# Start-up of phase 1: group 0 layer-norm statistics and normalisation split into two halves, with the Wk load and the group 1 statistics moved in the order

A Trainium2 kernel in raw Bass, reviewed for correctness before it was run.

## The reference

~~~python
import numpy as np
import jax
import jax.numpy as jnp
def _softmax(x, axis=-1):
    return jax.nn.softmax(x, axis=axis)
def _gelu(x):
    return jax.nn.gelu(x, approximate=True)
def _silu(x):
    return jax.nn.silu(x)
def _sigmoid(x):
    return jax.nn.sigmoid(x)
def _layernorm(x, axis=-1, eps=1e-05):
    m = jnp.mean(x, axis=axis, keepdims=True)
    v = jnp.var(x, axis=axis, keepdims=True)
    return (x - m) / jnp.sqrt(v + eps)
def _scatter_add(tgt, idx, src, axis=0):
    return tgt.at[idx].add(src)
def _segment_sum(src, seg, n):
    return jax.ops.segment_sum(src, seg, n)
kernel_name = 'mk_gps_d1_gnn_r8_305a37'
def setup_inputs(seed: int=0):
    np.random.seed(seed)
    _w = jnp.asarray
    def _rec_inputs():
        import jax
        import jax.numpy as jnp
        _gk = jax.random.key(seed)
        x = -0.0003713 + 1 * jax.random.normal(jax.random.fold_in(_gk, 1), (12500, 256), jnp.float32)
        src = jax.random.randint(jax.random.fold_in(_gk, 2), (200000,), 0, 12500, jnp.int32)
        dst = jnp.minimum((12500 * jax.random.uniform(jax.random.fold_in(_gk, 3), (200000,)) ** 2.0).astype(jnp.int32), 99999)
        _o = jnp.argsort(dst, stable=True)
        src = src[_o]
        dst = dst[_o]
        return (x, src, dst)
    x, src, dst = _rec_inputs()
    def _L0_gnn_setup():
        import jax, jax.numpy as jnp
        import numpy as np
        N, IN_CH, HEADS, OUT_CH, E = (6250, 256, 4, 64, 100000)
        key = jax.random.key(seed)
        k1, k2, k3, k4, k5 = jax.random.split(key, 5)
        x = jax.random.normal(k1, (N, IN_CH), dtype=jnp.float32)
        edge_index = jax.random.randint(k2, (2, E), 0, N, dtype=jnp.int64)
        bw = float(np.sqrt(6.0 / (IN_CH + HEADS * OUT_CH)))
        ba = float(np.sqrt(6.0 / (HEADS + OUT_CH)))
        weight = jax.random.uniform(k3, (IN_CH, HEADS * OUT_CH), jnp.float32, -bw, bw)
        attn_l = jax.random.uniform(k4, (HEADS, OUT_CH), jnp.float32, -ba, ba)
        attn_r = jax.random.uniform(k5, (HEADS, OUT_CH), jnp.float32, -ba, ba)
        return {'x': x, 'edge_index': edge_index, 'weight': weight, 'attn_l': attn_l, 'attn_r': attn_r}
    _L0_gnn_all = _L0_gnn_setup()
    _L0_gnn_in = {k: v for k, v in _L0_gnn_all.items() if k in ('weight', 'attn_l', 'attn_r')}
    del _L0_gnn_all
    def _L0_mix_setup():
        import jax, jax.numpy as jnp
        import numpy as np
        NHEAD = 8
        ATT_EPS = 1e-06
        LN_EPS = 1e-05
        def _layernorm(x, g, b):
            mu = jnp.mean(x, axis=-1, keepdims=True)
            var = jnp.mean(jnp.square(x - mu), axis=-1, keepdims=True)
            return (x - mu) * jax.lax.rsqrt(var + LN_EPS) * g + b
        key = jax.random.key(seed)
        ks = jax.random.split(key, 7)
        N, L, C = (4, 2048, 256)
        s = 1.0 / np.sqrt(C)
        return {'x': jax.random.normal(ks[0], (N, L, C), jnp.float32), 'Wq': jax.random.normal(ks[1], (C, C), jnp.float32) * s, 'Wk': jax.random.normal(ks[2], (C, C), jnp.float32) * s, 'Wv': jax.random.normal(ks[3], (C, C), jnp.float32) * s, 'Wm': jax.random.normal(ks[4], (C, C), jnp.float32) * s, 'W1': jax.random.normal(ks[5], (2 * C, 2 * C), jnp.float32) * (1.0 / np.sqrt(2 * C)), 'W2': jax.random.normal(ks[6], (2 * C, C), jnp.float32) * (1.0 / np.sqrt(2 * C)), 'g1': jnp.ones((C,), jnp.float32), 'b1': jnp.zeros((C,), jnp.float32), 'g2': jnp.ones((C,), jnp.float32), 'b2': jnp.zeros((C,), jnp.float32)}
    _L0_mix_all = _L0_mix_setup()
    _L0_mix_in = {k: v for k, v in _L0_mix_all.items() if k in ('Wq', 'Wk', 'Wv', 'Wm', 'W1', 'W2', 'g1', 'b1', 'g2', 'b2')}
    del _L0_mix_all
    def _L0_ffn_setup():
        import jax, jax.numpy as jnp
        import numpy as np
        B, A = (512, 8)
        IN, OUT = (256, 256)
        SH1, SH2 = (256, 128)
        EH1, EH2 = (128, 64)
        E, TOPK = (4, 2)
        def _shared_mlp(x, W1, b1, W2, b2, W3, b3):
            h = jax.nn.relu(x @ W1 + b1)
            h = jax.nn.relu(h @ W2 + b2)
            return h @ W3 + b3
        def _experts_mlp(x, eW1, eb1, eW2, eb2, eW3, eb3):
            h = jax.nn.relu(jnp.einsum('baf,efh->ebah', x, eW1) + eb1[:, None, None, :])
            h = jax.nn.relu(jnp.einsum('ebah,ehg->ebag', h, eW2) + eb2[:, None, None, :])
            o = jnp.einsum('ebag,ego->ebao', h, eW3) + eb3[:, None, None, :]
            return jnp.moveaxis(o, 0, -1)
        key = jax.random.key(seed)
        ks = jax.random.split(key, 16)
        s = 0.05
        return {'x': jax.random.normal(ks[0], (B, A, IN), jnp.float32), 'sW1': jax.random.normal(ks[1], (IN, SH1), jnp.float32) * s, 'sb1': jnp.zeros((SH1,), jnp.float32), 'sW2': jax.random.normal(ks[2], (SH1, SH2), jnp.float32) * s, 'sb2': jnp.zeros((SH2,), jnp.float32), 'sW3': jax.random.normal(ks[3], (SH2, OUT), jnp.float32) * s, 'sb3': jnp.zeros((OUT,), jnp.float32), 'eW1': jax.random.normal(ks[4], (E, IN, EH1), jnp.float32) * s, 'eb1': jnp.zeros((E, EH1), jnp.float32), 'eW2': jax.random.normal(ks[5], (E, EH1, EH2), jnp.float32) * s, 'eb2': jnp.zeros((E, EH2), jnp.float32), 'eW3': jax.random.normal(ks[6], (E, EH2, OUT), jnp.float32) * s, 'eb3': jnp.zeros((E, OUT), jnp.float32), 'gW': jax.random.normal(ks[7], (IN, E), jnp.float32) * s, 'gb': jnp.zeros((E,), jnp.float32)}
    _L0_ffn_all = _L0_ffn_setup()
    _L0_ffn_in = {k: v for k, v in _L0_ffn_all.items() if k in ('sW1', 'sb1', 'sW2', 'sb2', 'sW3', 'sb3', 'eW1', 'eb1', 'eW2', 'eb2', 'eW3', 'eb3', 'gW', 'gb')}
    del _L0_ffn_all
    return {'x': x, 'src': src, 'dst': dst, 'L0_gnn_weight': _L0_gnn_in['weight'], 'L0_gnn_attn_l': _L0_gnn_in['attn_l'], 'L0_gnn_attn_r': _L0_gnn_in['attn_r'], 'L0_mix_Wq': _L0_mix_in['Wq'], 'L0_mix_Wk': _L0_mix_in['Wk'], 'L0_mix_Wv': _L0_mix_in['Wv'], 'L0_mix_Wm': _L0_mix_in['Wm'], 'L0_mix_W1': _L0_mix_in['W1'], 'L0_mix_W2': _L0_mix_in['W2'], 'L0_mix_g1': _L0_mix_in['g1'], 'L0_mix_b1': _L0_mix_in['b1'], 'L0_mix_g2': _L0_mix_in['g2'], 'L0_mix_b2': _L0_mix_in['b2'], 'L0_ffn_sW1': _L0_ffn_in['sW1'], 'L0_ffn_sb1': _L0_ffn_in['sb1'], 'L0_ffn_sW2': _L0_ffn_in['sW2'], 'L0_ffn_sb2': _L0_ffn_in['sb2'], 'L0_ffn_sW3': _L0_ffn_in['sW3'], 'L0_ffn_sb3': _L0_ffn_in['sb3'], 'L0_ffn_eW1': _L0_ffn_in['eW1'], 'L0_ffn_eb1': _L0_ffn_in['eb1'], 'L0_ffn_eW2': _L0_ffn_in['eW2'], 'L0_ffn_eb2': _L0_ffn_in['eb2'], 'L0_ffn_eW3': _L0_ffn_in['eW3'], 'L0_ffn_eb3': _L0_ffn_in['eb3'], 'L0_ffn_gW': _L0_ffn_in['gW'], 'L0_ffn_gb': _L0_ffn_in['gb']}
def reference(x, src, dst, L0_gnn_weight, L0_gnn_attn_l, L0_gnn_attn_r, L0_mix_Wq, L0_mix_Wk, L0_mix_Wv, L0_mix_Wm, L0_mix_W1, L0_mix_W2, L0_mix_g1, L0_mix_b1, L0_mix_g2, L0_mix_b2, L0_ffn_sW1, L0_ffn_sb1, L0_ffn_sW2, L0_ffn_sb2, L0_ffn_sW3, L0_ffn_sb3, L0_ffn_eW1, L0_ffn_eb1, L0_ffn_eW2, L0_ffn_eb2, L0_ffn_eW3, L0_ffn_eb3, L0_ffn_gW, L0_ffn_gb):
    import jax
    import jax.numpy as jnp
    def _L0_gnn_ref(x, edge_index, weight, attn_l, attn_r):
        import jax, jax.numpy as jnp
        import numpy as np
        N, IN_CH, HEADS, OUT_CH, E = (6250, 256, 4, 64, 100000)
        heads, out_ch = attn_l.shape
        n = x.shape[0]
        xt = jnp.matmul(x, weight).reshape(-1, heads, out_ch)
        row, col = (edge_index[0], edge_index[1])
        alpha_l = jnp.einsum('ehd,hd->eh', xt[row], attn_l)
        alpha_r = jnp.einsum('ehd,hd->eh', xt[col], attn_r)
        alpha = jax.nn.softmax(jax.nn.leaky_relu(alpha_l + alpha_r, 0.01), axis=1)
        tmp = jnp.einsum('nh,nhd->nd', alpha[:n], xt[col[:n]])
        out = jnp.broadcast_to(tmp[:, None, :], (n, heads, out_ch))
        return out.reshape(n, heads * out_ch)
    def _L0_mix_ref(x, Wq, Wk, Wv, Wm, W1, W2, g1, b1, g2, b2):
        import jax, jax.numpy as jnp
        import numpy as np
        NHEAD = 8
        ATT_EPS = 1e-06
        LN_EPS = 1e-05
        def _layernorm(x, g, b):
            mu = jnp.mean(x, axis=-1, keepdims=True)
            var = jnp.mean(jnp.square(x - mu), axis=-1, keepdims=True)
            return (x - mu) * jax.lax.rsqrt(var + LN_EPS) * g + b
        N, L, C = x.shape
        H = NHEAD
        D = C // H
        q = (x @ Wq).reshape(N, L, H, D)
        k = (x @ Wk).reshape(N, L, H, D)
        v = (x @ Wv).reshape(N, L, H, D)
        Q = jax.nn.elu(q) + 1.0
        K = jax.nn.elu(k) + 1.0
        v = v / L
        KV = jnp.einsum('nshd,nshv->nhdv', K, v)
        Z = 1.0 / (jnp.einsum('nlhd,nhd->nlh', Q, K.sum(axis=1)) + ATT_EPS)
        msg = jnp.einsum('nlhd,nhdv,nlh->nlhv', Q, KV, Z) * L
        msg = msg.reshape(N, L, C) @ Wm
        msg = _layernorm(msg, g1, b1)
        h = jnp.concatenate([x, msg], axis=-1) @ W1
        h = jax.nn.relu(h) @ W2
        msg = _layernorm(h, g2, b2)
        return x + msg
    def _L0_ffn_ref(x, sW1, sb1, sW2, sb2, sW3, sb3, eW1, eb1, eW2, eb2, eW3, eb3, gW, gb):
        import jax, jax.numpy as jnp
        import numpy as np
        B, A = (512, 8)
        IN, OUT = (256, 256)
        SH1, SH2 = (256, 128)
        EH1, EH2 = (128, 64)
        E, TOPK = (4, 2)
        def _shared_mlp(x, W1, b1, W2, b2, W3, b3):
            h = jax.nn.relu(x @ W1 + b1)
            h = jax.nn.relu(h @ W2 + b2)
            return h @ W3 + b3
        def _experts_mlp(x, eW1, eb1, eW2, eb2, eW3, eb3):
            h = jax.nn.relu(jnp.einsum('baf,efh->ebah', x, eW1) + eb1[:, None, None, :])
            h = jax.nn.relu(jnp.einsum('ebah,ehg->ebag', h, eW2) + eb2[:, None, None, :])
            o = jnp.einsum('ebag,ego->ebao', h, eW3) + eb3[:, None, None, :]
            return jnp.moveaxis(o, 0, -1)
        all_out = _experts_mlp(x, eW1, eb1, eW2, eb2, eW3, eb3)
        shared = _shared_mlp(x, sW1, sb1, sW2, sb2, sW3, sb3)
        gates = jax.nn.softmax(x @ gW + gb, axis=-1)
        topv, topi = jax.lax.top_k(gates, TOPK)
        topw = jax.nn.softmax(topv, axis=-1)
        sel = jnp.take_along_axis(all_out, topi[:, :, None, :], axis=-1)
        gated = jnp.sum(sel * topw[:, :, None, :], axis=-1)
        return shared + gated
    edge_index = jnp.stack([src, dst])
    xn = _layernorm(x, axis=-1)
    x = x + _L0_gnn_ref(xn, edge_index, L0_gnn_weight, L0_gnn_attn_l, L0_gnn_attn_r) + _L0_mix_ref(xn[None], L0_mix_Wq, L0_mix_Wk, L0_mix_Wv, L0_mix_Wm, L0_mix_W1, L0_mix_W2, L0_mix_g1, L0_mix_b1, L0_mix_g2, L0_mix_b2)[0]
    x = x + _L0_ffn_ref(_layernorm(x, axis=-1)[None], L0_ffn_sW1, L0_ffn_sb1, L0_ffn_sW2, L0_ffn_sb2, L0_ffn_sW3, L0_ffn_sb3, L0_ffn_eW1, L0_ffn_eb1, L0_ffn_eW2, L0_ffn_eb2, L0_ffn_eW3, L0_ffn_eb3, L0_ffn_gW, L0_ffn_gb)[0]
    return x
_drawn_inputs = setup_inputs
def setup_inputs(seed=0):
    import zlib
    import numpy as np
    out = dict(_drawn_inputs(seed))
    spreads = {'L0_mix_g1': (1.0, 0.2),
     'L0_mix_b1': (0.0, 0.1),
     'L0_mix_g2': (1.0, 0.2),
     'L0_mix_b2': (0.0, 0.1),
     'L0_ffn_sb1': (0.0, 0.8),
     'L0_ffn_sb2': (0.0, 0.445),
     'L0_ffn_sb3': (0.0, 0.1),
     'L0_ffn_eb1': (0.0, 0.8),
     'L0_ffn_eb2': (0.0, 0.8),
     'L0_ffn_eb3': (0.0, 0.286),
     'L0_ffn_gb': (0.0, 0.8)}
    factors = {'L0_ffn_eW1': 3.066, 'L0_ffn_eW2': 2.679}
    for name, (base, spread) in spreads.items():
        noise = np.random.default_rng([zlib.crc32(name.encode()), seed]).standard_normal(out[name].shape)
        drawn = base * np.exp(spread * noise) if base else spread * noise
        out[name] = jnp.asarray(drawn.astype(out[name].dtype))
    for name, factor in factors.items():
        out[name] = (out[name] * factor).astype(out[name].dtype)
    return out
~~~

## The kernel before

This version passed the check below.

Parts that the change does not touch are left out, as marked.

~~~python
import math
from contextlib import ExitStack
import concourse.bass as bass
from concourse import mybir
F32 = mybir.dt.float32
F32R = mybir.dt.float32r
I32 = mybir.dt.int32
ALU = mybir.AluOpType
ACT = mybir.ActivationFunctionType
AXX = mybir.AxisListType.X
N_NODES = 12500
C = 256
HEADS, HEAD_CH = 4, 64
MIX_HEADS, MIX_CH = 8, 32
EXPERTS, TOPK = 4, 2
LN_EPS, ATT_EPS = 1e-5, 1e-6
P = 128
R = 128
T = 4
GR = R * T
NG = -(-N_NODES // GR)
LAST_T = 2
LAST_R = (N_NODES - (NG - 1) * GR) // LAST_T
LAST_AT = (NG - 1) * GR
CK = C // P
BANK = 512
LINE, HALF_LINE = 64, 32
MOVING, HELD = 0, 1
XT_W = C + HEADS
XA_W = XT_W + HEADS
KX_W = C + 2
XA_PITCH = KX_PITCH = 288
QUAD = 32
PARTS = (0, 8, 16)
E1_BANKS, Q_BANK, MT2_BANK = (4, 6, 7, 1), 2, 2
LAST_E1, LAST_OUT, S2_BANK = (6, 2, 3, 4), (6, 7, 2, 3), 7
END_E1, END_OUT, END_LOGITS, END_LOGITS_AT = (1, 5, 3, 6), (0, 1), 4, 2 * P
W_AT, W_TOTAL = {}, 0
for _name, _chunks, _cols in (("Wq", 2, 256), ("W1", 4, 512), ("W2", 4, 256), ("sW1", 2, 256), ("sW2", 2, 128),
                              ("sW3", 1, 256), ("eW1", 8, 128), ("eW3", 2, 256)):
    W_AT[_name] = (W_TOTAL, _cols)
    W_TOTAL += _chunks * _cols
SEMAPHORES = (
    "base", "den", "den_rows", "dx", "e1_mm", "e1_relu", "e2_hi", "e2_lo", "e2_mm", "e2_relu", "e2g",
    "g_hi", "g_split", "gate_rows", "gates", "gath0", "gath1", "gb", "gnn", "gw", "h_lo", "h_mm", "h_relu", "hb_mm", "ident", "lg", "lg_mm", "lt_mm",
    "idx0", "idx1", "k_exp", "kden", "k_hi", "k_mm", "k_split", "kf", "kvT", "kv_mm", "kx", "kxT", "kxs", "kxt_mm", "mT",
    "mT_hi", "m_mm", "m_norm", "masks", "mt", "mv_m", "mv_x1", "mv_y", "mv_z", "out", "out_mm", "p1_act",
    "p1_dve", "p1_pe", "p1_pool", "q", "q_den", "q_exp", "q_min", "q_mm", "qz", "qz_hi", "rs_m", "rs_x1", "rs_y",
    "rs_z", "s1_lo", "s1_mm", "s1_relu", "s2_lo", "s2_mm", "s2_out", "s2_relu", "scaleT", "scale_t", "soft_exp", "soft_sub",
    "st0", "st1", "t", "tab0", "tab1", "tables", "top_exp", "w2", "w2_mean", "w_first", "w_hi", "w_later", "w_lo",
    "w_split1", "wk", "wk_split", "xT_free", "xl0", "xl1", "xo0", "xo1", "x0", "x1", "x1T", "x1T_hi", "x1t", "x_split", "x_first", "x1t_first", "x1T_first", "x1T_hi_first", "xmid", "xn1", "xr_hi",
    "xr_ones", "t_e2", "t_out", "t_s1", "t_s2", "xt_mm", "xts", "y", "y0", "y1", "zT", "zf", "z_hi", "z_norm", "zeroed", "zt",
)
FIRST_LOADS, LATER_LOADS = 3, 27
def gps_layer(nc, A):
    ctx = ExitStack()
    with ctx:
        used = [0]
        def sb(name, shape, dt=F32, stack=ctx, side=None):
            lines = -(-4 * math.prod(shape[1:]) // LINE)
            if side is not None and used[0] % 2 != side:
                stack.enter_context(nc.sbuf_tensor(name + "_side", [P, LINE // 4], F32))
                used[0] += 1
            made = stack.enter_context(nc.sbuf_tensor(name, shape, dt))
            if -(-4 * math.prod(shape[1:]) // HALF_LINE) % 2:
                stack.enter_context(nc.sbuf_tensor(name + "_fill", [P, HALF_LINE // 4], F32))
            used[0] += lines
            return made
        S = {name: ctx.enter_context(nc.semaphore("s_" + name)) for name in SEMAPHORES}
        def tiles(g):
            return LAST_T if isinstance(g, int) and g == NG - 1 else T
        def nodes(g):
            return LAST_R if isinstance(g, int) and g == NG - 1 else R
        def pair_of(pair, t):
            return (2 * pair, 2 * pair + 1) if t == T else (pair,)
        def xn_done(groups):
            return T * (NG - 1) + LAST_T if isinstance(groups, int) and groups == NG else T * groups
        def due(count):
            return not isinstance(count, int) or count > 0
        table_xt = nc.dram_tensor("table_xt", [N_NODES, XT_W], F32)
        table_al = nc.dram_tensor("table_al", [N_NODES, HEADS], F32)
# ... lines 82 to 87 left out
        xT_hi_rows = nc.dram_tensor("xT_hi_table", [NG, P, CK * GR], F32).ap()
        xT_lo_rows = nc.dram_tensor("xT_lo_table", [NG, P, CK * GR], F32).ap()
        rn_rows = nc.dram_tensor("rn_table", [NG, R, 2 * T], F32).ap()
# ... lines 91 to 115 left out
        scale_rows = sb("scale_rows", [R, T, QUAD])
        rn1 = [sb(f"rn1_{n}", [R, 2, T]) for n in range(2)]
        rn2 = [sb(f"rn2_{n}", [R, 2, T]) for n in range(2)]
        xb = [sb(f"xb{n}", [R, T, C]) for n in range(2)]
        bn = [sb(f"bn_{n}", [R, T, 6]) for n in "xmyz"]
        mv = [sb(f"mv_{n}", [R, T, 2]) for n in "xmyzv"]
        rs = [sb(f"rs_{n}", [R, T]) for n in "xmyzv"]
        nm = [sb(f"nm_{n}", [R, T]) for n in "xmyzv"]
        veps = [sb(f"veps_{n}", [R, T]) for n in "xmyzv"]
        nmean = [sb(f"nmean_{n}", [R, T]) for n in "xmyzv"]
        LX, LM, LY, LZ = (0, 4), 1, 2, 3
        for n in range(2):
            nm[LX[n]] = rn1[n][:, 1, :]
        ctx0, before_ctx0 = ExitStack(), used[0]
        wk_raw = sb("wk_raw", [P, CK, C], stack=ctx0)
        wx_raw = sb("wx_raw", [P, CK, XA_W], stack=ctx0)
        attn_bc = sb("attn_bc", [P, 2, C], stack=ctx0)
# ... lines 133 to 147 left out
        wx_lo = sb("wx_lo", [P, CK, XA_PITCH], F32R, stack=ctx1, side=MOVING)
        x1T_hi = [sb(f"x1T_hi{n}", [P, CK, GR], F32R, stack=ctx1, side=HELD) for n in range(2)]
        x1T_lo = [sb(f"x1T_lo{n}", [P, CK, GR], F32R, stack=ctx1, side=HELD) for n in range(2)]
        wv = sb("wv", [P, CK, C], stack=ctx1)
# ... lines 152 to 209 left out
        psum = ctx.enter_context(nc.psum_tensor("psum", [P, 8, BANK], F32))
# ... lines 211 to 241 left out
        def load_idx(sp, v, par):
            n, t = nodes(v), tiles(v)
            for k, of in enumerate((src_rows, dst_rows)):
                sp.dma_start(idx[par][0:n, k, 0:t], group_of(of, v)).then_inc(S[f"idx{par}"], 16)
        def wr(name, chunks):
            at, cols = W_AT[name]
            return w_raw[:, at:at + chunks * cols].rearrange("p (c n) -> p c n", c=chunks)
        def rows_of(name):
            return A[name].rearrange("(c p) n -> p c n", p=P)
        def column(name):
            return A[name].rearrange("(c p) -> p c", p=P)
        plain_parts = [(0, W_AT["W1"][0] + 2 * 512), (W_AT["sW1"][0], W_AT["eW1"][0] + 2 * 128),
                       (W_AT["eW1"][0] + 2 * 128, W_TOTAL)]
        def leave_phase1(eng):
            eng.wait_ge(S["p1_pe"], 1)
            eng.wait_ge(S["p1_act"], 1)
            eng.wait_ge(S["p1_dve"], 1)
            eng.wait_ge(S["p1_pool"], 1)
        @block.sync
        def _(sp):
            def load_x(v, par, prefix):
                in_two(sp, flat(xb[par])[:, 0:tiles(v) * C], group_of(x_rows, v), f"{prefix}{par}", nodes(v))
            def store_xT(v, par):
                sp.wait_ge(S["x1T"], v + 1)
                sp.dma_start(xT_hi_rows[v], flat(x1T_hi[par]).bitcast(F32)).then_inc(S[f"xo{par}"], 16)
                sp.dma_start(xT_lo_rows[v], flat(x1T_lo[par]).bitcast(F32)).then_inc(S[f"xo{par}"], 16)
                in_two(sp, rn_rows[v], flat(rn1[par]), f"xo{par}")
            def load_xT(v, par):
                sp.dma_start(flat(xT_hi[par]).bitcast(F32), xT_hi_rows[v]).then_inc(S[f"xl{par}"], 16)
                sp.dma_start(flat(xT_lo[par]).bitcast(F32), xT_lo_rows[v]).then_inc(S[f"xl{par}"], 16)
            def load_rn(v, par):
                in_two(sp, flat(rn2[par]), rn_rows[v], f"y{par}")
            for half, sem in enumerate(("x_first", "x0")):
                cols = slice(2 * half * C, 2 * (half + 1) * C)
                in_two(sp, flat(xb[0])[:, cols], group_of(x_rows, 0)[:, cols], sem)
            load_x(1, 1, "x")
            sp.dma_start(wk_raw[:], rows_of("L0_mix_Wk")).then_inc(S["wk"], 16)
            sp.dma_start(wx_raw[:, :, 0:C], rows_of("L0_gnn_weight")).then_inc(S["w_first"], 16)
            sp.dma_start(attn_bc[:, 0, :], A["L0_gnn_attn_r"].rearrange("h d -> (h d)").partition_broadcast(P)).then_inc(
                S["w_first"], 16)
            sp.dma_start(attn_bc[:, 1, :], A["L0_gnn_attn_l"].rearrange("h d -> (h d)").partition_broadcast(P)).then_inc(
                S["w_first"], 16)
            sp.wait_ge(S["xn1"], T)
            load_x(2, 0, "x")
            def load(to, of):
                sp.dma_start(to, of, allow_slow_non_contiguous=True).then_inc(S["w_later"], 16)
            def load_weights(v):
                if v == 2:
                    load(wr("Wq", 2), rows_of("L0_mix_Wq"))
                elif v == 3:
                    load(wr("W1", 4)[:, 0:2, :], rows_of("L0_mix_W1")[:, 0:2, :])
                elif v == 4:
                    load(wr("W1", 4)[:, 2:4, :], rows_of("L0_mix_W1")[:, 2:4, :])
                elif v == 5:
                    load(wr("W2", 4), rows_of("L0_mix_W2"))
                elif v == 6:
                    load(wr("sW1", 2), rows_of("L0_ffn_sW1"))
                    load(wr("sW2", 2), rows_of("L0_ffn_sW2"))
                elif v == 7:
                    load(wr("sW3", 1), rows_of("L0_ffn_sW3"))
                    load(wr("eW3", 2), A["L0_ffn_eW3"].rearrange("e g n -> (e g) n").rearrange(
                        "(q p) n -> p q n", p=P))
                elif v == 8:
                    load(wr("eW1", 8), A["L0_ffn_eW1"].rearrange("e (c p) n -> p (e c) n", p=P))
                elif v == 9:
                    load(wv[:], rows_of("L0_mix_Wv"))
                    load(gw_raw[:], rows_of("L0_ffn_gW"))
                elif v == 10:
                    load(wm[:], rows_of("L0_mix_Wm"))
                    load(g1_col[:], column("L0_mix_g1"))
                elif v == 11:
# ... lines 313 to 328 left out
            def phase1(v, par):
                if not isinstance(v, int) or v + 3 < NG:
                    sp.wait_ge(S["xn1"], xn_done(v + 2))
                    load_x(v + 3, 1 - par, "x")
                elif v + 2 <= NG:
                    sp.wait_ge(S["xn1"], xn_done(v + 2))
                    load_x((v + 3) % 2, (v + 3) % 2, "y")
                    load_idx(sp, (v + 3) % 2, (v + 3) % 2)
                if isinstance(v, int) and v == NG - 3:
                    sp.wait_ge(S["xo0"], 4 * dma16(NG - 3, 0))
                    load_xT(0, 0)
                    load_rn(0, 0)
                if isinstance(v, int) and v == NG - 2:
                    sp.wait_ge(S["xo1"], 4 * dma16(NG - 2, 1))
                    load_rn(1, 1)
                if not isinstance(v, int) or v + 1 < NG:
# ... lines 345 to 353 left out
            sp.wait_ge(S["tab1"], 64 * (NG // 2))
            sp.wait_ge(S["xo0"], 4 * dma16(NG - 1, 0))
            sp.wait_ge(S["xo1"], 4 * dma16(NG - 2, 1))
            sp.wait_ge(S["hb_mm"], 1)
            sp.nop().then_inc(S["tables"], 1)
# ... lines 359 to 361 left out
            def phase2(i, par, a=True, c=True, more=True, next_xT=True):
                if next_xT:
                    sp.wait_ge(S["xT_free"], i)
                    load_xT(i + 1, 1 - par)
                if a and more:
                    sp.wait_ge(S[f"gath{par}"], 8 * dma16(i, par))
                    load_idx(sp, i + 2, par)
                if c:
                    if due(i - 1):
                        sp.wait_ge(S["out"], i - 1)
                    in_two(sp, out_rows[0][i - 2], flat(xmid[par]), f"st{par}")
                if a and more:
                    sp.wait_ge(S["t"], i + 1)
# ... lines 375 to 377 left out
            load_idx(sp, 2, 0)
            sp.wait_ge(S["xT_free"], 1)
            load_xT(2, 0)
            sp.wait_ge(S["gath1"], 8 * dma16(1, 1))
# ... lines 382 to 398 left out
        def _(pe):
# ... lines 400 to 409 left out
            def p1_transpose(v, par):
                if due(v):
                    pe.wait_ge(S["x1T"], v)
                transposes(xn1[par], 0, "x1t", "xn1", T * v, tiles(v))
            def p1_k(v, par):
                pe.wait_ge(S["x1T"], v + 1)
                if due(v):
                    pe.wait_ge(S["kf"], v)
# ... lines 418 to 432 left out
            def p1_kx(v, par, pair, first=False, last=False):
                if pair == 0:
                    pe.wait_ge(S["k_split"], v + 1)
                    pe.wait_ge(S["x_split"], v + 1)
                n, t = nodes(v), tiles(v)
                for j in pair_of(pair, t):
# ... lines 439 to 476 left out
            def p2_m(i):
                pe.wait_ge(S["qz"], i + 1)
                t = tiles(i)
                for j in range(t):
# ... lines 481 to 483 left out
                    if j % 2 or t < T:
                        last.then_inc(S["m_mm"], 1)
            def w1_part(half, o, b, x, t=T):
                for c in range(CK):
                    k = 2 * half + c
# ... lines 489 to 491 left out
                return last
            def first_k(half):
                for j in (2 * half, 2 * half + 1):
                    for c in range(CK):
# ... lines 496 to 499 left out
            for half, done in enumerate(("x1t_first", "x1t")):
                for j in range(2):
                    pe.wait_ge(S["xn1"], 2 * half + j + 1)
                    for c in range(CK):
                        last = pe.transpose(psum[:, 4 * half + c, j * R:(j + 1) * R],
                                            xn1[0][:, 2 * half + j, c * P:(c + 1) * P], ident[0:R, 0:R])
                last.then_inc(S[done], 1)
            pe.wait_ge(S["wk_split"], 1)
            pe.wait_ge(S["x1T_first"], 1)
            first_k(0)
            pe.wait_ge(S["x1T"], 1)
            first_k(1).then_inc(S["k_mm"], 1)
            p1_transpose(1, 1)
            pe.wait_ge(S["w_split1"], 1)
            for pair in range(2):
                p1_table(0, 0, pair)
# ... lines 516 to 574 left out
            def phase2(i, par, second=False):
# ... lines 576 to 580 left out
                w1_part(0, 2, 6, xT_old)
                w1_part(0, 3, 7, xT_old).then_inc(S["xT_free"], 1)
                if second:
                    pe.wait_ge(S["mT"], i)
# ... lines 585 to 720 left out
            def end_turn():
# ... lines 722 to 741 left out
                out_shared(i, END_OUT, 2, t)
                for q, done in enumerate(("t_e2", "e2_lo")):
                    pe.wait_ge(S[done], 1 if q == 0 else i - 1)
                    for j in range(t):
# ... lines 746 to 754 left out
            def turn1():
# ... lines 756 to 758 left out
                w1_part(0, 2, 6, xT0)
                w1_part(0, 3, 7, xT0).then_inc(S["xT_free"], 1)
                pe.wait_ge(S["mT"], 1)
                for o in range(2):
# ... lines 763 to 786 left out
        def _(act):
            def normalize(out, src, which, done, t=T):
                for j in range(t):
                    act.activation(out[:, j, :], src(j), ACT.Identity, bias=nm[which][:, j:j + 1],
                                   scale=rs[which][:, j:j + 1]).then_inc(S[done], 1)
            def p1_norm(v, par):
                act.wait_ge(S["rs_x1"], v + 1)
                if due(v - 1):
                    act.wait_ge(S["x1t"], v - 1)
                if due(v - 1):
                    act.wait_ge(S["x_split"], v - 1)
                normalize(xn1[par], lambda j: xb[par][:, j, :], LX[par], "xn1", tiles(v))
            def p1_copyT(v, par):
                act.wait_ge(S["x1t"], v + 1)
                if due(2 * (v - 1)):
                    act.wait_ge(S["xt_mm"], 2 * (v - 1))
                if due(4 * dma16(v - 2, par)):
                    act.wait_ge(S[f"xo{par}"], 4 * dma16(v - 2, par))
                t = tiles(v)
                act.activation(x1T_hi[par][:, :, 0:t * R], colT(0, 2, t), ACT.Copy).then_inc(S["x1T_hi"], 1)
            def phase1(v, par, more=2):
                act.wait_ge(S["k_mm"], v + 1)
                if due(v - 1):
                    act.wait_ge(S["k_split"], v - 1)
                t = tiles(v)
                act.activation(kf[par][:, 0:t, :], rows4(2, t), ACT.Exp).then_inc(S["k_exp"], 1)
                if more >= 1:
                    p1_copyT(v + 1, 1 - par)
                for pair in range(2):
                    act.wait_ge(S["xt_mm"], 2 * v + pair + 1)
                    if pair == 0:
                        if due(4 * dma16(v - 2, par)):
                            act.wait_ge(S[f"tab{par}"], 4 * dma16(v - 2, par))
                    to = slice(2 * pair, 2 * pair + 2) if t == T else slice(pair, pair + 1)
                    of = slice(4, 6) if t == T else slice(4 + pair, 5 + pair)
                    act.activation(als[par][:, to, :], psum[0:R, of, XT_W:XA_W], ACT.Copy)
                    act.activation(xts[par][:, to, :], psum[0:R, of, 0:XT_W], ACT.Copy).then_inc(S["xts"], 1)
                if more >= 2:
                    p1_norm(v + 2, par)
            p1_norm(0, 0)
            for half, (of, done) in enumerate((("x1t_first", "x1T_hi_first"), ("x1t", "x1T_hi"))):
                act.wait_ge(S[of], 1)
                act.activation(x1T_hi[0][:, :, 2 * half * R:2 * (half + 1) * R], colT(4 * half, 2, 2),
                               ACT.Copy).then_inc(S[done], 1)
            p1_norm(1, 1)
            phase1(0, 0)
            phase1(1, 1)
            steps(act, phase1, 2, NG - 3)
            act.wait_ge(S["w_later"], 16 * LATER_LOADS)
            for v in range(NG - 3, NG):
                phase1(v, v % 2, more=NG - 1 - v)
                if v == NG - 2:
                    act.wait_ge(S["w2_mean"], 1)
                    for k in range(4):
                        act.activation(wslice(w_hi, "W2", k), wslice(w_raw, "W2", k), ACT.Identity,
                                       bias=w2_nmean[:, k:k + 1])
                if v == NG - 1:
                    for c in range(CK):
                        act.activation(wslice(w_hi, "W1", 2 + c), wslice(w_raw, "W1", 2 + c), ACT.Identity,
                                       scale=g1_col[:, c:c + 1])
                lo, hi = plain_parts[v - (NG - 3)]
                act.activation(w_hi[:, lo:hi], w_raw[:, lo:hi], ACT.Copy).then_inc(S["w_hi"], 1)
            def p2_exp(i):
                act.wait_ge(S["q_min"], i + 1)
                n = tiles(i) * R
                act.activation(qf[:, :, 0:n], qf[:, :, 0:n], ACT.Exp).then_inc(S["q_exp"], 1)
            p2_exp(0)
# ... lines 854 to 858 left out
            act.drain().then_inc(S["p1_act"], 1)
            def relu_split(out, hi, b, bias, count, mm, done, t=T):
                if due(count):
                    act.wait_ge(S[mm], count)
                act.activation(out[:, 0:t * R], colT(b, t=t), ACT.Relu, bias=bias)
                act.activation(hi[:, 0:t * R], colT(b, t=t), ACT.Relu, bias=bias).then_inc(S[done], 1)
            def copy_scales(i, t=T):
                act.wait_ge(S["scale_t"], i - 1)
# ... lines 867 to 870 left out
            def expert(i, e, bank, t=T):
                act.wait_ge(S["e1_mm"], 4 * (i - 2) + e + 1)
                act.activation(e1[:, e, 0:t * R], colT(bank, t=t), ACT.Relu,
                               bias=e1_bias[:, e:e + 1]).then_inc(S["e1_relu"], 1)
            def soft_exp(i, a, c):
                act.wait_ge(S["soft_sub"], i + 1)
                part = slice(0 if c else 1, 2 if a else 1)
                act.activation(soft_e[:, part, :, :], soft[:, part, :, :], ACT.Exp).then_inc(S["soft_exp"], 1)
            def phase2(i, par, second=False):
# ... lines 880 to 884 left out
                def z_rows():
                    act.wait_ge(S["rs_z"], i - 1)
                    if due(i - 2):
                        act.wait_ge(S["zt"], i - 2)
                    normalize(row_z, lambda j: xmid[par][:, j, :], LZ, "z_norm")
                def z_high():
                    act.wait_ge(S["zt"], i - 1)
# ... lines 892 to 946 left out
            def second_shared(i, bank=S2_BANK, t=T):
                act.wait_ge(S["s2_mm"], i - 1)
                n = t * R
                act.activation(relu[2][:, 0, 0:n], colT(bank, t=t), ACT.Relu,
                               bias=s2_bias[:, 0:1]).then_inc(S["s2_out"], 1)
                act.drain()
                act.activation(s2_hi[:, 0:n], relu[2][:, 0, 0:n], ACT.Copy).then_inc(S["s2_relu"], 1)
            def second_experts(i, t=T):
                n = t * R
                for q in range(2):
                    act.wait_ge(S["e2_mm"], 2 * (i - 2) + q + 1)
                    act.activation(relu[0][:, q, 0:n], colT(2 + q, t=t), ACT.Relu,
                                   bias=e2_bias[:, q:q + 1]).then_inc(S["e2_relu"], 1)
                for q in range(2):
                    act.wait_ge(S["e2g"], 2 * (i - 2) + q + 1)
# ... lines 962 to 994 left out
            def end_turn():
                i, par, t = NG + 1, (NG + 1) % 2, LAST_T
                n = t * R
                act.wait_ge(S["rs_z"], i - 1)
                normalize(row_z, lambda j: xmid[par][:, j, :], LZ, "z_norm", t)
                act.wait_ge(S["zt"], i - 1)
                act.activation(zf[:, :, 0:n], colT(0, 2, t), ACT.Copy).then_inc(S["zf"], 1)
# ... lines 1002 to 1049 left out
        def _(dve):
            tt, ts, stt = dve.tensor_tensor, dve.tensor_scalar, dve.scalar_tensor_tensor
            def stats(which, tiles, src):
                for j in tiles:
                    dve.bn_stats(bn[which % 4][:, j, :], src(j))
            def aggregate(which, done):
                dve.drain()
                for j in range(T):
                    last = dve.bn_aggr(mv[which][:, j, :], bn[which % 4][:, j, :])
                last.then_inc(S[done], 1)
            def p1_stats(v, par):
                dve.drain()
                if due(2 * dma16(v, par)):
                    dve.wait_ge(S[f"x{par}"], 2 * dma16(v, par))
                if due(v - 1):
                    dve.wait_ge(S["rs_x1"], v - 1)
                stats(LX[par], range(tiles(v)), lambda j: xb[par][:, j, :])
                aggregate(LX[par], "mv_x1")
            def p1_lowT(v, par):
                dve.wait_ge(S["x1T_hi"], v + 1)
                t = tiles(v)
                now = slice(0, t * R)
                tt(x1T_lo[par][:, :, now], colT(0, 2, t), x1T_hi[par][:, :, now], ALU.subtract).then_inc(S["x1T"], 1)
            def phase1(v, par, more=2):
                if due(v - 1):
                    dve.wait_ge(S["kx"], v - 1)
                t = tiles(v)
                dve.wait_ge(S["xn1"], xn_done(v + 1))
                if isinstance(v, int) and v < 2:
                    dve.wait_ge(S["xr_ones"], 1)
                dve.tensor_copy(xr_hi[par][:, 0:t, 0:C], xn1[par][:, 0:t, :]).then_inc(S["xr_hi"], 1)
                if more >= 2:
                    p1_stats(v + 2, par)
                dve.wait_ge(S["k_exp"], v + 1)
                k = kf[par][:, 0:t, :]
                ts(k, k, 1.0, None, ALU.min)
                dve.drain()
                stt(k, rows4(2, t), 1.0, k, ALU.add, ALU.max).then_inc(S["kf"], 1)
                if more >= 1:
                    p1_lowT(v + 1, 1 - par)
                dve.drain()
                dve.tensor_copy(k_hi[par][:, 0:t, :], k).then_inc(S["k_hi"], 1)
            dve.wait_ge(S["x_first"], 32)
            stats(LX[0], (0, 1), lambda j: xb[0][:, j, :])
            dve.wait_ge(S["x0"], 32)
            stats(LX[0], (2, 3), lambda j: xb[0][:, j, :])
            aggregate(LX[0], "mv_x1")
            p1_stats(1, 1)
            dve.wait_ge(S["wk"], 16)
            dve.tensor_copy(wk_hi[:], wk_raw[:])
            dve.drain()
            tt(wk_lo[:], wk_raw[:], wk_hi[:], ALU.subtract).then_inc(S["wk_split"], 1)
            for half, (of, done) in enumerate((("x1T_hi_first", "x1T_first"), ("x1T_hi", "x1T"))):
                part = slice(2 * half * R, 2 * (half + 1) * R)
                dve.wait_ge(S[of], 1)
                tt(x1T_lo[0][:, :, part], colT(4 * half, 2, 2), x1T_hi[0][:, :, part], ALU.subtract).then_inc(S[done], 1)
            dve.wait_ge(S["w_first"], 16 * FIRST_LOADS)
            for s in range(2):
                tt(attn_prod[:, s, :, :], wx_raw[:, :, 0:C],
                   attn_bc[:, s, :].unsqueeze(1).broadcast_to([P, CK, C]), ALU.mult)
            dve.drain()
            for s in range(2):
                dve.reduce_sum(wx_raw[:, :, C + HEADS * s:C + HEADS * (s + 1)],
                               attn_prod[:, s, :, :].rearrange("p c (h d) -> p c h d", h=HEADS), AXX)
            dve.drain()
            dve.tensor_copy(wx_hi[:, :, 0:XA_W], wx_raw[:])
            dve.drain()
            tt(wx_lo[:, :, 0:XA_W], wx_raw[:], wx_hi[:, :, 0:XA_W], ALU.subtract).then_inc(S["w_split1"], 1)
            phase1(0, 0)
            phase1(1, 1)
            steps(dve, phase1, 2, NG - 3)
            w2 = w_raw[:, W_AT["W2"][0]:W_AT["W2"][0] + 4 * C].rearrange("p (k n) -> p k n", k=4)
            per = MIX_HEADS // CK
            def small_constants():
                dve.memset(head_mask[:], 0.0)
                dve.drain()
                for h in range(P // MIX_CH):
                    dve.memset(head_mask[h * MIX_CH:(h + 1) * MIX_CH, h * MIX_CH:(h + 1) * MIX_CH], 1.0)
                dve.wait_ge(S["w_later"], 16 * LATER_LOADS)
                for e in range(EXPERTS):
                    hi, lo = PARTS[0] + e, PARTS[1] + e
                    tt(gate_sel[:, e // 2, e % 2 * HEAD_CH:(e % 2 + 1) * HEAD_CH],
                       ident[:, hi:hi + 1].broadcast_to([P, HEAD_CH]),
                       ident[:, lo:lo + 1].broadcast_to([P, HEAD_CH]), ALU.add)
# ... lines 1134 to 1300 left out
            def phase2(i, par, a=True, b=True, c=True, more=True, second=False):
# ... lines 1302 to 1379 left out
                if b:
# ... lines 1381 to 1389 left out
                    if due(i):
                        dve.wait_ge(S["base"], i)
                    tt(xmid[1 - par][:], xmid[1 - par][:], base[:], ALU.add).then_inc(S["xmid"], 1)
                    dve.drain()
                    if due(i - 1):
# ... lines 1395 to 1401 left out
                if c:
                    if due(i - 1):
                        dve.wait_ge(S["out_mm"], i - 1)
                    tt(xmid[par][:], xmid[par][:], rows4(2), ALU.add).then_inc(S["out"], 1)
            def gated(i, t=T):
                now = slice(0, t * R)
# ... lines 1408 to 1460 left out
            def end_turn():
# ... lines 1462 to 1484 left out
                for j in range(t):
                    at = xmid[par][:, j, :]
                    dve.wait_ge(S["out_mm"], i - 2 + j + 1)
                    tt(at, at, psum[0:R, END_OUT[j], 0:C], ALU.add).then_inc(S["t_out"], 1)
# ... lines 1489 to 1497 left out
            def message_stats(i):
                if due(i):
                    dve.wait_ge(S["rs_m"], i)
                for pair in range(2):
                    dve.wait_ge(S["m_mm"], 2 * i + pair + 1)
                    stats(LM, (2 * pair, 2 * pair + 1), lambda j: rowt(6, j))
                aggregate(LM, "mv_m")
            def turn0():
                dve.wait_ge(S["kv_mm"], 1)
# ... lines 1507 to 1520 left out
            def turn1():
# ... lines 1522 to 1541 left out
                for j in range(T):
                    last = stt(xmid[0][:, j, :], rowt(0, j), rs[LY][:, j:j + 1], g2_bc[:], ALU.mult, ALU.mult)
                last.then_inc(S["y"], 1)
                dve.drain()
                tt(xmid[0][:], xmid[0][:], base[:], ALU.add).then_inc(S["xmid"], 1)
                dve.drain()
                stats(LZ, range(T), lambda j: xmid[0][:, j, :])
                aggregate(LZ, "mv_z")
                feature_low(2, Q_BANK)
                soft_chain_in(1, 1, True, False)
# ... lines 1552 to 1557 left out
            dve.wait_ge(S["masks"], 1)
            dve.wait_ge(S["gw"], 16)
            phase2(2, 0, second=True)
            steps(dve, phase2, 3, NG - 1)
            phase2(NG - 1, (NG - 1) % 2, more=False)
            last_turn()
            end_turn()
        @block.gpsimd
        def _(pool):
            ptt, pts = pool.tensor_tensor, pool.tensor_scalar
            def rstd(which, mvs, count, done, plus_one=None):
                if due(count):
                    pool.wait_ge(S[mvs], count)
                ptt(veps[which][:], mv[which][:, :, 1], eps[:], ALU.add)
                pts(nmean[which][:], mv[which][:, :, 0], -1.0, None, ALU.mult)
                pool.drain()
                ptt(rs[which][:], veps[which][:], neg_half[:], ALU.pow)
                pool.drain()
                if plus_one is not None:
                    pts(plus_one, rs[which][:], 1.0, None, ALU.add)
                ptt(nm[which][:], nmean[which][:], rs[which][:], ALU.mult).then_inc(S[done], 1)
            pool.memset(ident[:], 0.0)
            pool.memset(neg_half[:], -0.5)
            pool.memset(eps[:], LN_EPS)
            pool.drain()
            pool.affine_select(out=ident[:], in_=ident[:], compare_op=ALU.not_equal, fill=1.0, base=0,
                               pattern=[[-1, P]], channel_multiplier=1).then_inc(S["ident"], 1)
            rstd(LX[0], "mv_x1", 1, "rs_x1", plus_one=rn1[0][:, 0, :])
            pool.memset(gate_w[:], 0.0)
            pool.memset(ob_raw[0:QUAD, :], 0.0)
            pool.memset(out_bias[:].bitcast(F32), 0.0).then_inc(S["zeroed"], 1)
            for n in range(2):
                pool.memset(xr_hi[n][:, :, C:C + 1].bitcast(F32), 1.0)
                pool.memset(xr_hi[n][:, :, C + 1:C + 2].bitcast(F32), 0.0)
                last = pool.memset(xr_lo[n][:, :, C:C + 2].bitcast(F32), 0.0)
            last.then_inc(S["xr_ones"], 1)
            def p1_rstd(v, par):
                if due(T * (v - 1)):
                    pool.wait_ge(S["xn1"], T * (v - 1))
                if due(4 * dma16(v - 2, par)):
                    pool.wait_ge(S[f"xo{par}"], 4 * dma16(v - 2, par))
                rstd(LX[par], "mv_x1", v + 1, "rs_x1", plus_one=rn1[par][:, 0, :])
            def phase1(v, par, more=True):
                pool.wait_ge(S["xr_hi"], v + 1)
                if due(v - 1):
                    pool.wait_ge(S["kx"], v - 1)
                ptt(xr_lo[par][:, :, 0:C], xn1[par][:], xr_hi[par][:, :, 0:C], ALU.subtract).then_inc(S["x_split"], 1)
                if more:
                    p1_rstd(v + 2, par)
                pool.wait_ge(S["k_hi"], v + 1)
                ptt(k_lo[par][:], kf[par][:], k_hi[par][:], ALU.subtract).then_inc(S["k_split"], 1)
            p1_rstd(1, 1)
            phase1(0, 0)
            pool.memset(beats[:], 1.0)
            pool.memset(scale_rows[:], 0.0)
# ... lines 1613 to 1632 left out
            def phase2(i, par, a=True, b=True, c=True, more=True):
# ... lines 1634 to 1650 left out
                if b:
                    if due(i - 1):
                        pool.wait_ge(S["y"], i - 1)
                    rstd(LY, "mv_y", i, "rs_y")
                if a:
                    if due(T * i):
                        pool.wait_ge(S["m_norm"], T * i)
                    rstd(LM, "mv_m", i + 1, "rs_m")
                if b:
                    if due(T * (i - 1)):
                        pool.wait_ge(S["z_norm"], T * (i - 1))
                    rstd(LZ, "mv_z", i, "rs_z")
            def last_turn():
                i, now = NG, slice(0, LAST_T * R)
                for n in range(2):
                    pool.wait_ge(S["h_relu"], 4 * (i - 1) + 2 * n + 2)
                    low(h_lo[:, 2 * n:2 * n + 2, now], relu[n][:, :, now], h_hi[:, 2 * n:2 * n + 2, now], "h_lo")
                rstd(LY, "mv_y", i, "rs_y")
                pool.wait_ge(S["z_norm"], T * (i - 1))
                rstd(LZ, "mv_z", i, "rs_z")
            def turn0():
                pool.wait_ge(S["tables"], 1)
# ... lines 1673 to 1676 left out
                pool.drain()
                rstd(LM, "mv_m", 1, "rs_m")
                gathers(1, (2, 3))
                pool.drain()
# ... lines 1681 to 1697 left out
_INS = ["x", "src", "dst", "L0_gnn_weight", "L0_gnn_attn_l", "L0_gnn_attn_r", "L0_mix_Wq", "L0_mix_Wk", "L0_mix_Wv",
# ... lines 1699 to 1701 left out
def kernel(**inputs):
# ... lines 1703 to 1707 left out
    for name in _INS:
        a = np.ascontiguousarray(inputs[name])
        arrays[f"in_{name}"] = a
        aps[name] = nc.dram_tensor(f"in_{name}", a.shape, mybir.dt.from_np(a.dtype), kind="ExternalInput").ap()
    aps["out"] = nc.dram_tensor("out_0", (N_NODES, C), F32, kind="ExternalOutput").ap()
# ... lines 1713 to 1716 left out
~~~

## The change

The change shortens the start of the kernel. The first two tiles of group 0 are aggregated as soon as their half of the x load lands, announced on `mv_first`, and normalised on `rs_first`, so that PE can begin transposing while the other two tiles are still on their way. The Wk load is issued ahead of group 1's x load, and the group 1 statistics move behind the first x1T split. This lets the Wk split and the first K matmuls start earlier.

~~~diff
--- before.py
+++ after.py
@@ -47,9 +47,9 @@
     "mT_hi", "m_mm", "m_norm", "masks", "mt", "mv_m", "mv_x1", "mv_y", "mv_z", "out", "out_mm", "p1_act",
     "p1_dve", "p1_pe", "p1_pool", "q", "q_den", "q_exp", "q_min", "q_mm", "qz", "qz_hi", "rs_m", "rs_x1", "rs_y",
     "rs_z", "s1_lo", "s1_mm", "s1_relu", "s2_lo", "s2_mm", "s2_out", "s2_relu", "scaleT", "scale_t", "soft_exp", "soft_sub",
     "st0", "st1", "t", "tab0", "tab1", "tables", "top_exp", "w2", "w2_mean", "w_first", "w_hi", "w_later", "w_lo",
-    "w_split1", "wk", "wk_split", "xT_free", "xl0", "xl1", "xo0", "xo1", "x0", "x1", "x1T", "x1T_hi", "x1t", "x_split", "x_first", "x1t_first", "x1T_first", "x1T_hi_first", "xmid", "xn1", "xr_hi",
+    "w_split1", "wk", "wk_split", "xT_free", "xl0", "xl1", "xo0", "xo1", "x0", "x1", "x1T", "x1T_hi", "x1t", "x_split", "x_first", "rs_first", "mv_first", "x1t_first", "x1T_first", "x1T_hi_first", "xmid", "xn1", "xr_hi",
     "xr_ones", "t_e2", "t_out", "t_s1", "t_s2", "xt_mm", "xts", "y", "y0", "y1", "zT", "zf", "z_hi", "z_norm", "zeroed", "zt",
 )
 FIRST_LOADS, LATER_LOADS = 3, 27
 def gps_layer(nc, A):
@@ -273,10 +273,10 @@
                 in_two(sp, flat(rn2[par]), rn_rows[v], f"y{par}")
             for half, sem in enumerate(("x_first", "x0")):
                 cols = slice(2 * half * C, 2 * (half + 1) * C)
                 in_two(sp, flat(xb[0])[:, cols], group_of(x_rows, 0)[:, cols], sem)
+            sp.dma_start(wk_raw[:], rows_of("L0_mix_Wk")).then_inc(S["wk"], 16)
             load_x(1, 1, "x")
-            sp.dma_start(wk_raw[:], rows_of("L0_mix_Wk")).then_inc(S["wk"], 16)
             sp.dma_start(wx_raw[:, :, 0:C], rows_of("L0_gnn_weight")).then_inc(S["w_first"], 16)
             sp.dma_start(attn_bc[:, 0, :], A["L0_gnn_attn_r"].rearrange("h d -> (h d)").partition_broadcast(P)).then_inc(
                 S["w_first"], 16)
             sp.dma_start(attn_bc[:, 1, :], A["L0_gnn_attn_l"].rearrange("h d -> (h d)").partition_broadcast(P)).then_inc(
@@ -822,9 +822,13 @@
                     act.activation(als[par][:, to, :], psum[0:R, of, XT_W:XA_W], ACT.Copy)
                     act.activation(xts[par][:, to, :], psum[0:R, of, 0:XT_W], ACT.Copy).then_inc(S["xts"], 1)
                 if more >= 2:
                     p1_norm(v + 2, par)
-            p1_norm(0, 0)
+            for half, ready in enumerate(("rs_first", "rs_x1")):
+                act.wait_ge(S[ready], 1)
+                for j in (2 * half, 2 * half + 1):
+                    act.activation(xn1[0][:, j, :], xb[0][:, j, :], ACT.Identity, bias=nm[LX[0]][:, j:j + 1],
+                                   scale=rs[LX[0]][:, j:j + 1]).then_inc(S["xn1"], 1)
             for half, (of, done) in enumerate((("x1t_first", "x1T_hi_first"), ("x1t", "x1T_hi"))):
                 act.wait_ge(S[of], 1)
                 act.activation(x1T_hi[0][:, :, 2 * half * R:2 * (half + 1) * R], colT(4 * half, 2, 2),
                                ACT.Copy).then_inc(S[done], 1)
@@ -1090,20 +1094,27 @@
                 dve.drain()
                 dve.tensor_copy(k_hi[par][:, 0:t, :], k).then_inc(S["k_hi"], 1)
             dve.wait_ge(S["x_first"], 32)
             stats(LX[0], (0, 1), lambda j: xb[0][:, j, :])
+            dve.drain()
+            for j in (0, 1):
+                last = dve.bn_aggr(mv[LX[0]][:, j, :], bn[LX[0] % 4][:, j, :])
+            last.then_inc(S["mv_first"], 1)
             dve.wait_ge(S["x0"], 32)
             stats(LX[0], (2, 3), lambda j: xb[0][:, j, :])
-            aggregate(LX[0], "mv_x1")
-            p1_stats(1, 1)
+            dve.drain()
+            for j in (2, 3):
+                last = dve.bn_aggr(mv[LX[0]][:, j, :], bn[LX[0] % 4][:, j, :])
+            last.then_inc(S["mv_x1"], 1)
             dve.wait_ge(S["wk"], 16)
             dve.tensor_copy(wk_hi[:], wk_raw[:])
             dve.drain()
             tt(wk_lo[:], wk_raw[:], wk_hi[:], ALU.subtract).then_inc(S["wk_split"], 1)
             for half, (of, done) in enumerate((("x1T_hi_first", "x1T_first"), ("x1T_hi", "x1T"))):
                 part = slice(2 * half * R, 2 * (half + 1) * R)
                 dve.wait_ge(S[of], 1)
                 tt(x1T_lo[0][:, :, part], colT(4 * half, 2, 2), x1T_hi[0][:, :, part], ALU.subtract).then_inc(S[done], 1)
+            p1_stats(1, 1)
             dve.wait_ge(S["w_first"], 16 * FIRST_LOADS)
             for s in range(2):
                 tt(attn_prod[:, s, :, :], wx_raw[:, :, 0:C],
                    attn_bc[:, s, :].unsqueeze(1).broadcast_to([P, CK, C]), ALU.mult)
@@ -1581,9 +1592,8 @@
             pool.memset(eps[:], LN_EPS)
             pool.drain()
             pool.affine_select(out=ident[:], in_=ident[:], compare_op=ALU.not_equal, fill=1.0, base=0,
                                pattern=[[-1, P]], channel_multiplier=1).then_inc(S["ident"], 1)
-            rstd(LX[0], "mv_x1", 1, "rs_x1", plus_one=rn1[0][:, 0, :])
             pool.memset(gate_w[:], 0.0)
             pool.memset(ob_raw[0:QUAD, :], 0.0)
             pool.memset(out_bias[:].bitcast(F32), 0.0).then_inc(S["zeroed"], 1)
             for n in range(2):
~~~

## The check

The check is the build for the chip, then a run in the instruction-level simulator with its race detector on. The run must end, and the outputs must be finite and agree with the reference within bounds. The ways it can end:

A. it passes
B. a data race: two accesses to the same memory (SBUF, PSUM or DRAM) that nothing orders, a PSUM bank conflict among them
C. a semaphore race: a wait that different increments can meet, or an increment or clear that is not ordered with a wait and can change what the wait sees
D. deadlock or hang: instructions wait on each other for ever, whether the build finds the cycle, the simulator stops, or the run times out
E. NaN or inf turns up in an output or on the way
F. wrong values: finite, but they differ from the reference by more than the check allows
G. a read of memory that was never written or still holds another tile's data, or an access out of bounds
H. the build refuses the kernel: no space, an operand or instruction that the hardware rules do not allow, or a check of the builder such as low-precision accumulation
I. the chip stops the program with an error

## The review, before the run

**Semaphore `rs_first` (least trusted).** ACT now opens with `for half, ready in enumerate(("rs_first", "rs_x1")): act.wait_ge(S[ready], 1)`. A producer must raise `rs_first` to 1. The name is new in this version, so no unchanged or omitted line can refer to it: the old `S` had no such key. The added lines contain it only in the semaphore list and in this ACT wait.

The natural producer is Pool's `rstd`, whose last instruction does `.then_inc(S[done], 1)`. The Pool hunk only deletes `rstd(LX[0], "mv_x1", 1, "rs_x1", plus_one=rn1[0][:, 0, :])` and adds nothing. Its header, `-1581,9 +1592,8`, is one line fewer, and the hunk offsets (+4 in ACT, +7 in DVE, giving 11 at Pool) leave no room for an unseen insertion before it. The count of `rs_first` is therefore 0 against a wait for 1.

**Semaphore `mv_first`.** DVE raises it once after `bn_aggr` of tiles 0 and 1. Nothing waits on it. This is the mirror image: the reciprocal-root step that should sit between `mv_first` and `rs_first` is missing.

**Semaphore `rs_x1`.** Its first increment was the deleted call. The remaining Pool calls are `p1_rstd(v, par)`, starting with `p1_rstd(1, 1)`, which waits `mv_x1 >= 2`. Even without `rs_first`, the count would stay one short: `p1_norm(1, 1)` needs `rs_x1 >= 2`, while Pool's group 1 call brings it only to 1. The group 0 contents of `rs[0]`, `nm[0]` and `rn1[0]` would also never be written before ACT used them as scale and bias.

**Where each engine stops.**
- ACT waits at `rs_first >= 1`, with `xn1` at 0.
- PE waits at `pe.wait_ge(S["xn1"], 2 * half + j + 1)`, that is `xn1 >= 1`, so `x1t_first` stays 0.
- DVE finishes both half aggregates (`mv_first` = 1, `mv_x1` = 1) and the Wk split. It then waits at `x1T_hi_first >= 1`, which ACT raises only after `x1t_first`. `p1_stats(1, 1)` now stands behind that wait, so `mv_x1` stays at 1.
- Pool finishes its memsets and waits in `p1_rstd(1, 1)` for `mv_x1 >= 2`.
- SP issues the first loads and waits at `S["xn1"] >= T`.

No engine can move.

**Suppose the rstd calls had been there.** Moving `p1_stats(1, 1)` after the x1T split is safe in itself. It feeds `mv_x1` = 2, which only group 1 needs, and the first split depends on group 0 alone. The order on DVE is then acyclic.

**Checked and found safe before the stop.**
- `bn[0]` is shared by both parities because `LX` is (0, 4) and is taken modulo 4. Tiles 0–1 and 2–3 are disjoint, a `dve.drain()` stands before each aggregate, and `p1_stats` begins with a drain.
- `mv[LX[0]]` halves are written in disjoint columns and no engine reads them.
- `xb[0]` halves are guarded by `x_first >= 32` and `x0 >= 32`, matching two DMAs of 16 each from `in_two`.
- The `wk_raw` load moves ahead of `load_x(1, 1, "x")`. The two have different destinations and semaphores, and DVE waits `wk >= 16` before reading.
- `wk_hi` is written, drained, then read by the subtract.
- The four ACT normalisations would raise `xn1` by 4, as `p1_norm(0, 0)` did, so later counts such as `xn_done` agree.
- About 132 semaphores are named, under the 256 the Trainium skill overview gives for a NeuronCore, of which some are reserved. The new operands have the shapes of the old ones, so the build has no evident reason to refuse.
- Numerics are unchanged in form, and no output is ever produced.

A race or an uninitialised read would have to show in the short prefix that runs, and none does: ACT is held before its first read of `rs[0]`.

Chances: A 1%, B 1%, C 1%, D 94%, E 0.5%, F 0.5%, G 1%, H 1%, I 0%.

Forecast: D

## The result

The version deadlocked.

~~~text
DeadlockException: Deadlock detected!
simulate(): machine quiescent with 37 timeline(s) still parked — deadlock:
  core 0 I-3318: parked on SemWait { wait: SyncWait { sync_type: semaphore, id: 208, ant_name: Some("s_rs_first"), wait_mode: sem_ge_imm, wait_value: Some(1), wait_reg: None }, receive_overhead_ns: 8 }
  core 0 I-3319: parked on DeviceAcquire { device: Engine { engine: Activation, component: WAIT_STAGE }, role: OTHER, parts: DeviceParts { mask: 65535, mode: 0 } }
  core 0 I-3321: parked on DeviceAcquire { device: Engine { engine: Activation, component: WAIT_STAGE }, role: OTHER, parts: DeviceParts { mask: 65535, mode: 0 } }
  core 0 I-3322: parked on DeviceAcquire { device: Engine { engine: Activation, component: WAIT_STAGE }, role: OTHER, parts: DeviceParts { mask: 65535, mode: 0 } }
  core 0 I-3324: parked on DeviceAcquire { device: Engine { engine: Activation, component: WAIT_STAGE }, role: OTHER, parts: DeviceParts { mask: 65535, mode: 0 } }
  core 0 I-3326: parked on DeviceAcquire { device: Engine { engine: Activation, component: WAIT_STAGE }, role: OTHER, parts: DeviceParts { mask: 65535, mode: 0 } }
  core 0 I-3328: parked on DeviceAcquire { device: Engine { engine: Activation, component: WAIT_STAGE }, role: OTHER, parts: DeviceParts { mask: 65535, mode: 0 } }
  core 0 I-3329: parked on DeviceAcquire { device: Engine { engine: Activation, component: WAIT_STAGE }, role: OTHER, parts: DeviceParts { mask: 65535, mode: 0 } }
  core 0 I-3330: parked on DeviceAcquire { device: Engine { engine: Activation, component: WAIT_STAGE }, role: OTHER, parts: DeviceParts { mask: 65535, mode: 0 } }
  core 0 I-3337: parked on DeviceAcquire { device: Engine { engine: Activation, component: ISSUE_QUEUE }, role: OTHER, parts: DeviceParts { mask: 65535, mode: 0 } }
  core 0 I-4136: parked on SemWait { wait: SyncWait { sync_type: semaphore, id: 212, ant_name: Some("s_x1T_hi_first"), wait_mode: sem_ge_imm, wait_value: Some(1), wait_reg: None }, receive_overhead_ns: 7 }
  core 0 I-4138: parked on DeviceAcquire { device: Engine { engine: DVE, component: WAIT_STAGE }, role: OTHER, parts: DeviceParts { mask: 65535, mode: 0 } }
  core 0 I-4139: parked on DeviceAcquire { device: Engine { engine: DVE, component: WAIT_STAGE }, role: OTHER, parts: DeviceParts { mask: 65535, mode: 0 } }
  core 0 I-5532: parked on SemWait { wait: SyncWait { sync_type: semaphore, id: 149, ant_name: Some("s_mv_x1"), wait_mode: sem_ge_imm, wait_value: Some(2), wait_reg: None }, receive_overhead_ns: 3
~~~

## The repair

A later version passed the same check. Against the failing version:

~~~diff
--- before.py
+++ after.py
@@ -1587,18 +1587,28 @@
                 if plus_one is not None:
                     pts(plus_one, rs[which][:], 1.0, None, ALU.add)
                 ptt(nm[which][:], nmean[which][:], rs[which][:], ALU.mult).then_inc(S[done], 1)
             pool.memset(ident[:], 0.0)
             pool.memset(neg_half[:], -0.5)
             pool.memset(eps[:], LN_EPS)
             pool.drain()
             pool.affine_select(out=ident[:], in_=ident[:], compare_op=ALU.not_equal, fill=1.0, base=0,
                                pattern=[[-1, P]], channel_multiplier=1).then_inc(S["ident"], 1)
+            for half, (of, done) in enumerate((("mv_first", "rs_first"), ("mv_x1", "rs_x1"))):
+                two = slice(2 * half, 2 * half + 2)
+                pool.wait_ge(S[of], 1)
+                ptt(veps[LX[0]][:, two], mv[LX[0]][:, two, 1], eps[:, two], ALU.add)
+                pts(nmean[LX[0]][:, two], mv[LX[0]][:, two, 0], -1.0, None, ALU.mult)
+                pool.drain()
+                ptt(rs[LX[0]][:, two], veps[LX[0]][:, two], neg_half[:, two], ALU.pow)
+                pool.drain()
+                pts(rn1[0][:, 0, two], rs[LX[0]][:, two], 1.0, None, ALU.add)
+                ptt(nm[LX[0]][:, two], nmean[LX[0]][:, two], rs[LX[0]][:, two], ALU.mult).then_inc(S[done], 1)
             pool.memset(gate_w[:], 0.0)
             pool.memset(ob_raw[0:QUAD, :], 0.0)
             pool.memset(out_bias[:].bitcast(F32), 0.0).then_inc(S["zeroed"], 1)
             for n in range(2):
                 pool.memset(xr_hi[n][:, :, C:C + 1].bitcast(F32), 1.0)
                 pool.memset(xr_hi[n][:, :, C + 1:C + 2].bitcast(F32), 0.0)
                 last = pool.memset(xr_lo[n][:, :, C:C + 2].bitcast(F32), 0.0)
             last.then_inc(S["xr_ones"], 1)
             def p1_rstd(v, par):
~~~

## Why

**The fault.** The change splits the aggregation of the statistics and the normalisation of group 0 into two halves on two of the three engines that compute them (the x load, the `bn_stats` and the PE transposes were already in halves). DVE produces the statistics in halves, `last.then_inc(S["mv_first"], 1)` and then `last.then_inc(S["mv_x1"], 1)`. ACT consumes the scales in halves, `for half, ready in enumerate(("rs_first", "rs_x1")): act.wait_ge(S[ready], 1)`. Pool should stand between the two and turn variance into `rs` and `nm`.

On Pool the change only deletes `rstd(LX[0], "mv_x1", 1, "rs_x1", plus_one=rn1[0][:, 0, :])`. After that, no instruction raises `rs_first` and no instruction waits on `mv_first`.

**How the engines stop, in code order.**
- ACT: the wait on `rs_first` stands first in its stream. The four normalisations that raise `xn1` follow. After them comes the wait on `x1t_first`, and then the copy that raises `x1T_hi_first`. No engine holds the increment that ACT needs. The tool shows I-3318 parked on `s_rs_first` with `wait_value: Some(1)`.
- PE: `pe.wait_ge(S["xn1"], 2 * half + j + 1)` needs `xn1 >= 1` first and comes before the increment of `x1t_first`. `xn1` is 0. The printed part of the message does not show PE.
- DVE: `mv_first` and `mv_x1` each reach 1 and the Wk split is issued. Then comes the wait on `x1T_hi_first`, and only behind it the moved `p1_stats(1, 1)`. I-4136 is parked on `s_x1T_hi_first`, and two more printed instructions are parked behind it, waiting to acquire the DVE wait stage.
- Pool: after its memsets it reaches `p1_rstd(1, 1)`, whose `rstd` waits for `mv_x1` at v + 1 = 2. The second increment is in `p1_stats(1, 1)`, which DVE has not reached. I-5532 is parked on `s_mv_x1` with `wait_value: Some(2)`.

Pool thus waits for DVE, DVE for ACT, and ACT for an increment that does not exist. This is a chain with a missing end, not a closed cycle.

**The repair.** It adds one loop of ten lines on Pool, before `pool.memset(gate_w[:], 0.0)`. `for half, (of, done) in enumerate((("mv_first", "rs_first"), ("mv_x1", "rs_x1"))):` with `pool.wait_ge(S[of], 1)` joins the unused producer to the unsatisfied consumer. The last `ptt` with `.then_inc(S[done], 1)` raises `rs_first` in the first trip and `rs_x1` in the second.

The lines between them are the cure rather than a bare signal. They write columns 0–1 and then 2–3 of `veps`, `nmean`, `rs`, `rn1[0]` and `nm`. ACT reads `rs` and `nm` as scale and bias. `store_xT` sends `rn1[0]` to DRAM. An increment alone would have let ACT read scales that nothing had written (not run).

The second trip also restores the first count of `rs_x1`. `p1_norm(1, 1)` needs 2, and `p1_rstd(1, 1)` supplies the second.

Putting the deleted `rstd` call back would not have been enough, since it raises only `rs_x1` (not run).

**What has nothing to do with it.** The earlier Wk load and the moved `p1_stats(1, 1)` are kept in the version that passed. The move of `p1_stats(1, 1)` only explains why Pool is seen waiting for `mv_x1` to reach 2. With the old order Pool would have gone further while ACT stayed parked (not run).

**Not settled.** The message counts 37 parked timelines and 14 lines are printed, so the stops of PE and SP rest on the code. No timing is shown, so whether the split saves time is open.

## On a chip

It would do harm on a chip: ACT would wait for a semaphore value that no instruction produces, and the execute would end in a timeout. This rests on the code and on the Trainium skill page "Debugging Trainium Hangs", which lists unsatisfiable semaphore waits among the usual causes of a hang. No run on a chip is shown.

## The review in hindsight

The review was right in both cause and letter. The deciding step was to ask, for each of the two new semaphores, who raises it and who waits on it: "The added lines contain it only in the semaphore list and in this ACT wait." It closed the doubt about omitted lines in two ways: the old `S` had no such key, and the hunk offsets 4 and 7 add up to the 11 seen at Pool.

It then predicted the stop of each engine. The three semaphore waits that the tool prints match it: `s_rs_first` at 1, `s_x1T_hi_first` at 1 and `s_mv_x1` at 2. It also saw that `rs_x1` would be one short and that `rs[0]`, `nm[0]` and `rn1[0]` would go unwritten. These are the other two things the repair puts right.

One small looseness did not affect the outcome. The line that `x_first >= 32` matches "two DMAs of 16 each from `in_two`" rests on a helper whose body is left out. The unchanged waits on the same semaphores in the passing version support it.

## What to carry to other kernels

When a hand-synchronised stage is split into halves, follow the data through every engine in the chain and check that each new semaphore has both an increment and a wait. A semaphore that is raised and never waited on, next to one that is waited on and never raised, suggests a missing step between them. When a call is deleted, check that everything still needed from it is replaced: its increment for later counts, and the buffers it wrote as well as the signal. In a deadlock report, look first for the parked wait that no instruction in the code can satisfy, since the other waits may only stand behind it.
